# A change to a kernel

A Trainium2 kernel in Tile. Each change is traced through the code before it is run; then its result is given, and at the end why.

## The inputs

From the reference program:

~~~python
kernel_name = 'mk_conv_seq_d4_conv_nhwc64_106bd7'
~~~

The reference program's inputs, by name, type and shape:

~~~text
x: float32 [4, 64, 64, 64]
L0_conv_Wq: float32 [64, 64]
L0_conv_bq: float32 [64]
L0_conv_Wk: float32 [64, 64]
L0_conv_bk: float32 [64]
L0_conv_Wv: float32 [64, 64]
L0_conv_bv: float32 [64]
L0_conv_gamma: float32 [1]
L1_conv_ln1_g: float32 [64]
L1_conv_ln1_b: float32 [64]
L1_conv_pw1_w: float32 [64, 256]
L1_conv_pw1_b: float32 [256]
L1_conv_dw_w: float32 [3, 3, 1, 256]
L1_conv_dw_b: float32 [256]
L1_conv_sca_w: float32 [128, 128]
L1_conv_sca_b: float32 [128]
L1_conv_pw2_w: float32 [128, 64]
L1_conv_pw2_b: float32 [64]
L1_conv_beta: float32 [1, 1, 1, 64]
L1_conv_ln2_g: float32 [64]
L1_conv_ln2_b: float32 [64]
L1_conv_pw3_w: float32 [64, 256]
L1_conv_pw3_b: float32 [256]
L1_conv_pw4_w: float32 [128, 64]
L1_conv_pw4_b: float32 [64]
L1_conv_gamma: float32 [1, 1, 1, 64]
L3_conv_g_W: float32 [64, 32]
L3_conv_g_b: float32 [32]
L3_conv_phi_W: float32 [64, 32]
L3_conv_phi_b: float32 [32]
L3_conv_theta_W: float32 [64, 32]
L3_conv_theta_b: float32 [32]
L3_conv_w_W: float32 [32, 64]
L3_conv_w_b: float32 [64]
L3_conv_gamma: float32 [64]
L3_conv_beta: float32 [64]
~~~

## The kernel

This version passes the check below. Parts that the changes do not touch are left out, as marked.

~~~python
from contextlib import ExitStack
import concourse.bass as bass
import concourse.tile as tile
from concourse import mybir
from concourse.masks import make_identity
from concourse._compat import with_exitstack
F32 = mybir.dt.float32
AF = mybir.ActivationFunctionType
ALU = mybir.AluOpType
AX = mybir.AxisListType
PSUM = bass.MemoryType.PSUM
@with_exitstack
def general_path(ctx: ExitStack, tc: tile.TileContext, a: dict, out: bass.AP):
    nc = tc.nc
    B, H, W, C = a["x"].shape
    N = H * W
    assert (B, H, W, C) == (4, 64, 64, 64)
    EPS1, EPS3 = 1e-6, 1e-3
    const = ctx.enter_context(tc.tile_pool(name="const", bufs=1))
    keep = ctx.enter_context(tc.tile_pool(name="keep", bufs=1))
    big = ctx.enter_context(tc.tile_pool(name="big", bufs=3))
    xp = ctx.enter_context(tc.tile_pool(name="xp", bufs=3))
    wk = ctx.enter_context(tc.tile_pool(name="wk", bufs=8))
    vp = ctx.enter_context(tc.tile_pool(name="vp", bufs=1))
    sm = ctx.enter_context(tc.tile_pool(name="sm", bufs=3))
    pp = ctx.enter_context(tc.tile_pool(name="pp", bufs=2, space=PSUM))
    pa = ctx.enter_context(tc.tile_pool(name="pa", bufs=2, space=PSUM))
    def new_ps():
        return pp.tile([128, 1024], F32, tag="ps", name="ps")
    def new_acc():
        return pa.tile([128, 1024], F32, tag="acc", name="acc")
    def new_wk():
        return wk.tile([128, 1024], F32, tag="wk", name="wk")
    def new_big():
        return big.tile([128, 66 * 66], F32, tag="big", name="big")
    def new_x():
        return xp.tile([128, 32 * 65], F32, tag="x", name="x")[:, 0:2048]
    def new_xp():
        t = xp.tile([128, 32 * 65], F32, tag="x", name="x")
        return t.rearrange("p (w h) -> p w h", h=65)
    mm = nc.tensor.matmul
    act = nc.scalar.activation
    stt = nc.vector.scalar_tensor_tensor
    xr = keep.tile([128, 2, N], F32, name="xr")
    wy = keep.tile([128, 2, W, C], F32, name="wy")
    for bp in range(2):
        src = a["x"][2 * bp : 2 * bp + 2].rearrange("b h w c -> (b h) (w c)")
# ... lines 48 to 50 left out
    ident = const.tile([128, 128], F32, name="ident")
    make_identity(nc, ident)
    jmat = const.tile([128, 128], F32, name="jmat")
# ... lines 54 to 56 left out
    cmat = const.tile([128, 128], F32, name="cmat")
    nc.vector.tensor_sub(cmat, ident, jmat)
    bnmat = const.tile([128, 128], F32, name="bnmat")
    nc.gpsimd.memset(bnmat, 1.0 / (B * N))
    ones = const.tile([128, 64], F32, name="ones")
    nc.gpsimd.memset(ones, 1.0)
    eps1 = const.tile([128, 1], F32, name="eps1")
    nc.gpsimd.memset(eps1, EPS1)
    eps3 = const.tile([128, 1], F32, name="eps3")
# ... lines 66 to 83 left out
    rows = const.tile([n_rows, 128], F32, name="rows")
# ... lines 85 to 97 left out
    vec = const.tile([128, n_rows], F32, name="vec")
    ps = new_ps()
# ... lines 100 to 104 left out
    def V(nm, i=0, lo=0, hi=128):
        k = col[nm] + i
        return vec[lo:hi, k : k + 1]
    gam0 = const.tile([128, 1], F32, name="gam0")
# ... lines 109 to 111 left out
    def bcast_rows(nm):
        n = a[nm].shape[0]
        t = const.tile([128, n], F32, name="bc_" + nm)
        nc.gpsimd.dma_start(
            out=t, in_=a[nm].rearrange("(o n) -> o n", o=1).to_broadcast([128, n])
        )
        return t
# ... lines 119 to 123 left out
    def load2(nm):
        n = a[nm].shape[1]
        t = const.tile([128, n], F32, name="w_" + nm)
        for d in range(2):
            nc.gpsimd.dma_start(out=t[64 * d : 64 * d + 64, :], in_=a[nm])
        return t
# ... lines 130 to 133 left out
    def doubled(nm):
        n = a[nm].shape[1]
        t = const.tile([128, 2, 64], F32, name="d_" + nm)
        if n < 64:
            nc.gpsimd.memset(t, 0.0)
        for d in range(2):
            for e in range(2):
                nc.gpsimd.dma_start(out=t[64 * d : 64 * d + 64, e, 0:n], in_=a[nm])
        return t.rearrange("p e n -> p (e n)")
# ... lines 143 to 146 left out
    sca = const.tile([128, 128], F32, name="sca")
    nc.gpsimd.dma_start(out=sca, in_=a["L1_conv_sca_w"])
    pw2 = const.tile([128, C], F32, name="pw2")
    nc.gpsimd.dma_start(out=pw2, in_=a["L1_conv_pw2_w"])
    pw4 = const.tile([128, C], F32, name="pw4")
    nc.gpsimd.dma_start(out=pw4, in_=a["L1_conv_pw4_w"])
    www = const.tile([128, 65], F32, name="www")
# ... lines 154 to 157 left out
    diag = const.tile([128, 9, 128], F32, name="diag")
    for k in range(9):
        nc.vector.tensor_scalar_mul(diag[:, k, :], ident, V("L1_conv_dw_w", 2 * k))
    pwb = const.tile([128, 2, 2], F32, name="pwb")
# ... lines 162 to 164 left out
        ps = new_ps()
# ... lines 166 to 168 left out
    resb = const.tile([128, 2], F32, name="resb")
# ... lines 170 to 184 left out
    def tok(x, s, j):
        if len(x.shape) == 3:
            return x[64 * s : 64 * s + 64, bass.ts(j, 8), 0:64]
        return x[64 * s : 64 * s + 64, bass.ts(j, 512)]
    def layer0(x):
# ... lines 190 to 198 left out
        v = vp.tile([128, 32, C], F32, tag="v", name="v")
# ... lines 200 to 215 left out
        before = None
        for t in range(33):
            now = None
            if t < 32:
                e = [new_wk() for _ in range(4)]
                nmx = sm.tile([128, 4], F32, tag="nmx", name="nmx")
                sums = sm.tile([128, 4], F32, tag="sums", name="sums")
                vq = sm.tile([128, 4, C], F32, tag="vq", name="vq")
# ... lines 224 to 248 left out
            if now:
                nm = sm.tile([128, 1], F32, tag="nm", name="nm")
                nc.vector.tensor_reduce(nm, nmx, AX.X, ALU.min)
                wr = sm.tile([128, 4], F32, tag="wr", name="wr")
                act(wr, nmx, AF.Exp, bias=nm, scale=-1.0)
                tot = sm.tile([128, 1], F32, tag="tot", name="tot")
                prod = sm.tile([128, 4], F32, tag="prod", name="prod")
                stt(prod, sums, 1.0, wr, ALU.mult, ALU.mult, accum_out=tot)
                rec = sm.tile([128, 1], F32, tag="rec", name="rec")
# ... lines 258 to 288 left out
    def layer1(x):
# ... lines 290 to 316 left out
        ysum = sm.tile([128, 4], F32, tag="ysum", name="ysum")
# ... lines 318 to 347 left out
        ytot = sm.tile([128, 1], F32, tag="ytot", name="ytot")
        nc.vector.tensor_reduce(ytot, ysum, AX.X, ALU.add)
        ps = new_ps()
        mm(ps[:, 0:1], sca, ytot, start=True, stop=True)
        ch = sm.tile([128, 1], F32, tag="ch", name="ch")
        nc.vector.tensor_scalar(ch, ps[:, 0:1], 1.0 / N, V("L1_conv_sca_b"), ALU.mult, ALU.add)
        pw2s = sm.tile([128, C], F32, tag="pw2s", name="pw2s")
# ... lines 355 to 397 left out
    def neg_max(nmr, lhs, rhs, chunks):
        mx = sm.tile([128, 8, 4], F32, tag="mx", name="mx")
# ... lines 400 to 405 left out
        nm = sm.tile([128, 8], F32, tag="nm8", name="nm8")
        nc.vector.tensor_reduce(nm, mx, AX.X, ALU.max, negate=True)
        ps = new_ps()
        nc.tensor.transpose(ps[0:8, 0:128], nm, ident)
        nc.vector.tensor_copy(nmr, ps[0:8, 0:128])
    def layer2(x, b):
# ... lines 412 to 421 left out
        def maxima(ib):
            nmr = sm.tile([8, 128], F32, tag="nmr", name="nmr")
            neg_max(
                nmr,
                lambda r, ic: ko[0:64, bass.ts(ic, 128)],
                lambda r, jc: ko[0:64, bass.ts(jc, 512)],
                range(8 * ib, 8 * ib + 8),
            )
            nc.sync.dma_start(
                out=qm[64:65, bass.ts(ib, 1024)].rearrange("o (t n) -> o t n", t=8), in_=nmr
            )
# ... lines 433 to 480 left out
    def layer3(b):
# ... lines 482 to 502 left out
        gx = vp.tile([128, 32, 33], F32, tag="gx", name="gx")
# ... lines 504 to 519 left out
        def maxima(nb):
            nmr = sm.tile([8, 128], F32, tag="nmr", name="nmr")
# ... lines 522 to 534 left out
        for nb in range(4):
# ... lines 536 to 570 left out
            for r in range(2):
# ... lines 572 to 576 left out
                rec = sm.tile([128, 8], F32, tag="rec8", name="rec8")[p0 : p0 + 64, :]
# ... lines 578 to 592 left out
    def channel_mean(src):
        ps = new_ps()
        for bp in range(2):
            part = sm.tile([128, C], F32, tag="part", name="part")
            nc.vector.tensor_reduce(part, src(bp).rearrange("p w c -> p c w"), AX.X, ALU.add)
            mm(ps[:, 0:C], bnmat, part, start=bp == 0, stop=bp == 1)
        return ps[:, 0:C]
    mean = const.tile([128, C], F32, name="mean")
    nc.vector.tensor_copy(mean, channel_mean(lambda bp: wy[:, bp]))
    def squares(bp):
        nc.vector.tensor_sub(wy[:, bp], wy[:, bp], mean.unsqueeze(1).to_broadcast([128, W, C]))
        t = new_big()[:, 0:N].rearrange("p (w c) -> p w c", c=C)
        act(t, wy[:, bp], AF.Square)
        return t
    scale = const.tile([128, C], F32, name="scale")
    act(scale, channel_mean(squares), AF.Sqrt, bias=eps3)
# ... lines 609 to 621 left out
LO, HI = 1e-26, 1e26
@with_exitstack
def fast_path(ctx: ExitStack, tc: tile.TileContext, a: dict, out: bass.AP, bad):
    nc = tc.nc
    B, H, W, C = a["x"].shape
    N = H * W
    assert (B, H, W, C) == (4, 64, 64, 64)
    EPS1, EPS3 = 1e-6, 1e-3
    const = ctx.enter_context(tc.tile_pool(name="const", bufs=1))
    keep = ctx.enter_context(tc.tile_pool(name="keep", bufs=1))
    big = ctx.enter_context(tc.tile_pool(name="big", bufs=5))
    ep = ctx.enter_context(tc.tile_pool(name="ep", bufs=6))
    tp = ctx.enter_context(tc.tile_pool(name="tp", bufs=2))
    xn = ctx.enter_context(tc.tile_pool(name="xn", bufs=1))
    sm = ctx.enter_context(tc.tile_pool(name="sm", bufs=2))
    pp = ctx.enter_context(tc.tile_pool(name="pp", bufs=3, space=PSUM))
    pa = ctx.enter_context(tc.tile_pool(name="pa", bufs=2, space=PSUM))
    PW = 65
    def new_ps(name="ps"):
        return pp.tile([128, 1024], F32, tag="ps", name=name)
    def new_acc(name="acc"):
        return pa.tile([128, 512], F32, tag="acc", name=name)
    def new_e(name="e"):
        return ep.tile([128, 2048], F32, tag="e", name=name)
    def new_t(name="t"):
        return tp.tile([128, 1024], F32, tag="t", name=name)
    def new_big(name):
        return big.tile([128, 4096], F32, tag="big", name=name)
    def new_pad(name="pad"):
        return big.tile([128, 66 * PW + 2], F32, tag="pad", name=name, bufs=1)
    mm = nc.tensor.matmul
    act = nc.scalar.activation
    stt = nc.vector.scalar_tensor_tensor
    X = keep.tile([128, B, 2048], F32, name="X")
    by_rows = "h (p q w) c -> p h q (w c)"
    rows_x = []
    def fetch_x(b, queues):
        if b % 2 == 0:
            fetch_x.both = new_big("xr")
        t = fetch_x.both[:, bass.ts(b % 2, 2048)].rearrange("p (q n) -> p q n", n=128)
        src = a["x"][b].rearrange(by_rows, p=2, q=16)
        for g in range(2):
            for p in range(2):
                (queues[p] if b == 0 else queues[g]).dma_start(
                    out=t[64 * p : 64 * p + 64, bass.ts(g, 8)], in_=src[p, :, bass.ts(g, 8)]
                )
        rows_x.append(t)
    qk = const.tile([64, 128], F32, name="qk")
# ... lines 670 to 672 left out
    bq = const.tile([64, 1], F32, name="bq")
    nc.sync.dma_start(out=bq, in_=a["L0_conv_bq"].rearrange("(n o) -> n o", o=1))
    gam0 = const.tile([128, 1], F32, name="gam0")
# ... lines 676 to 678 left out
    ident = const.tile([128, 128], F32, name="ident")
    make_identity(nc, ident)
    def blocks(nm, weight, n_out, places, width):
        t = const.tile([128, width], F32, name=nm)
        nc.gpsimd.memset(t, 0.0)
        for s, o in places:
            nc.gpsimd.dma_start(out=t[64 * s : 64 * s + 64, o : o + n_out], in_=a[weight])
        return t
    wv = blocks("wv", "L0_conv_Wv", 64, [(0, 0), (1, 64)], 128)
    def bcast_rows(nm):
        n = a[nm].shape[0]
        t = const.tile([128, n], F32, name="bc_" + nm)
        nc.gpsimd.dma_start(
            out=t, in_=a[nm].rearrange("(o n) -> o n", o=1).to_broadcast([128, n])
        )
        return t
# ... lines 695 to 723 left out
    vec = const.tile([128, n_rows], F32, name="vec")
    for b in range(1, B):
        fetch_x(b, (nc.sync, nc.sync))
    def V(nm, i=0, lo=0, hi=128):
        k = col[nm] + i
        return vec[lo:hi, k : k + 1]
    gb = bcast_rows("L3_conv_g_b")
    pw1 = blocks("pw1", "L1_conv_pw1_w", 256, [(0, 0), (1, 0)], 256)
    sca = const.tile([128, 128], F32, name="sca")
    nc.gpsimd.dma_start(out=sca, in_=a["L1_conv_sca_w"])
    pw2 = const.tile([128, C], F32, name="pw2")
    nc.gpsimd.dma_start(out=pw2, in_=a["L1_conv_pw2_w"])
    pw3 = blocks("pw3", "L1_conv_pw3_w", 256, [(0, 0), (1, 0)], 256)
    pw4 = const.tile([128, C], F32, name="pw4")
# ... lines 738 to 741 left out
    wo = const.tile([128, C], F32, name="wo")
    for k in range(4):
        nc.gpsimd.dma_start(out=wo[32 * k : 32 * k + 32, :], in_=a["L3_conv_w_W"])
    wq = const.tile([128, 128], F32, name="wq")
    bqk = const.tile([128, 1], F32, name="bqk")
    cmat = const.tile([128, 128], F32, name="cmat")
    nc.gpsimd.memset(cmat, 0.0)
    jsel = const.tile([128, 32], F32, name="jsel")
# ... lines 750 to 753 left out
    eps1 = const.tile([128, 1], F32, name="eps1")
    nc.gpsimd.memset(eps1, EPS1)
    eps3 = const.tile([128, 1], F32, name="eps3")
    nc.gpsimd.memset(eps3, EPS3)
    ones = const.tile([128, 64], F32, name="ones")
    nc.gpsimd.memset(ones, 1.0)
    half = const.tile([128, 256], F32, name="half")
    pwb = const.tile([128, 2, 2], F32, name="pwb")
    resb = const.tile([128, 2], F32, name="resb")
    def fold_qk():
        ps = new_ps()
# ... lines 765 to 771 left out
        ps = new_ps()
# ... lines 773 to 781 left out
        ps = new_ps()
# ... lines 783 to 785 left out
        ps = new_ps()
# ... lines 787 to 797 left out
        ps = new_ps()
# ... lines 799 to 811 left out
    sums0 = const.tile([128, B, 32], F32, name="sums0")
    sums2 = const.tile([128, B, 32], F32, name="sums2")
    inv3 = const.tile([128, 2 * B + 1], F32, name="inv3")
    bst = const.tile([128, B, 2, 2, 6], F32, name="bst")
    def load_x(b):
        for g in range(2):
            ps = new_ps()
            for i in range(8):
                nc.tensor.transpose(ps[:, bass.ts(i, 128)], rows_x[b][:, 8 * g + i, :], ident)
            (nc.vector.tensor_copy if g else nc.scalar.copy)(X[:, b, bass.ts(g, 1024)], ps)
            yield 3.0
    def tok(x, s, j):
        return x[64 * s : 64 * s + 64, bass.ts(j, 512)]
    items, due = [], {}
    def at(i, fn):
        due.setdefault(i, []).append(fn)
    class Lane:
        def __init__(self):
            self.now, self.next, self.gens = 0.0, 0.0, []
        def add(self, *gens):
            if not self.gens:
                self.next = self.now
            self.gens += gens
        def step(self):
            try:
                self.next = max(self.next, self.now - 8.0) + next(self.gens[0])
            except StopIteration:
                self.gens.pop(0)
        def tick(self, us):
            self.now += us
            while self.gens and self.next <= self.now:
                self.step()
        def drain(self):
            while self.gens:
                self.step()
# ... lines 847 to 850 left out
    def project0(b):
# ... lines 852 to 856 left out
        for j, w in once if b else ((0, "q"), (0, "v"), (1, "q"), (2, "q"), (1, "v"), (3, "q")):
            ps = new_ps()
            if w == "once":
                for o in range(2):
                    for s in range(2):
# ... lines 862 to 864 left out
                        )
                qs = m.q.rearrange("p (s n) -> p s n", s=2)
                for o in range(2):
                    own, other = slice(64 * o, 64 * o + 64), slice(64 - 64 * o, 128 - 64 * o)
                    n = bass.ts(2 * j + o, 512)
                    nc.vector.tensor_scalar_add(
                        qs[own, :, n], ps[own, :].rearrange("p (s n) -> p s n", s=2), bqk[own, :]
                    )
                    nc.sync.dma_start(out=qs[other, :, n], in_=qs[own, :, n])
            elif w == "q":
                for o in range(0, 128, 64):
                    for s in range(2):
# ... lines 877 to 880 left out
                for s in range(2):
                    nc.vector.tensor_scalar_add(
                        m.q[:, 2048 * s + 512 * j : 2048 * s + 512 * j + 512], ps[:, bass.ts(s, 512)], bqk
                    )
            else:
                for i in range(8):
                    mm(ps[:, bass.ts(i, 128)], x[:, bass.ts(8 * j + i, 128)], wv, start=True, stop=True)
                for s in range(2):
# ... lines 889 to 892 left out
                    )
            yield 3.4
    def layer0(b):
        x, m, first = X[:, b], im[b], len(items)
        tiles = {}
        def scores(t):
            es = [new_e() for _ in range(2)]
            zs = sm.tile([128, 4], F32, tag="zs", name="zs", bufs=4)
            vq = sm.tile([128, C], F32, tag="vq", name="vq", bufs=4)
            for g in range(4):
                ps = new_ps()
                for c in range(2):
                    for r in range(2):
                        rows_ = slice(64 * r, 64 * r + 64)
                        mm(
                            ps[64 * c : 64 * c + 64, bass.ts(r, 512)],
# ... lines 909 to 911 left out
                act(
                    es[g // 2][:, bass.ts(g % 2, 1024)], ps, AF.Exp, bias=SHIFT0,
                    accum_out=zs[:, g : g + 1],
                )
            tiles[t] = es, vq, zs
        def scale(t):
            es, vq, zs = tiles[t]
            tot = sums0[:, b, t : t + 1]
            nc.vector.tensor_reduce(tot, zs, AX.X, ALU.add)
            rec = sm.tile([128, 1], F32, tag="rec", name="rec")
            nc.vector.reciprocal(rec, tot)
            nc.vector.tensor_scalar_mul(vq, m.v[:, t, :], rec)
        def products(p, half):
            accs = [new_acc() for _ in range(2)]
            for t in (2 * p, 2 * p + 1):
                es, vq, _ = tiles[t]
                for g in range(2):
                    for r in range(2):
                        mm(
                            accs[g][64 * r : 64 * r + 64, :], vq,
                            es[half][:, 1024 * g + 512 * r : 1024 * g + 512 * r + 512],
                            start=t == 2 * p, stop=t == 2 * p + 1,
                        )
            for g in range(2):
                cols = bass.ts(2 * half + g, 512)
                stt(
                    (x if p == 15 else m.y)[:, cols], accs[g], gam0,
                    (m.y if p else x)[:, cols], ALU.mult, ALU.add,
                )
        for t in range(32):
            items.append((lambda t=t: scores(t), 3.6))
        for p in range(16):
            for half in range(2):
                at(first + 2 * p + 2 + half, lambda p=p, half=half: products(p, half))
        for t in range(32):
            at(first + t, lambda t=t: scale(t))
    def norm(x, y):
        sq = [new_t("sq"), new_t("sq")]
        for i in range(2):
            act(sq[i], x[:, bass.ts(i, 1024)], AF.Square)
        yield 4.0
        ps = new_ps()
        for i, src in enumerate(((x, x), (sq[0], sq[1]))):
            for j in range(4):
                c = 512 * j if i == 0 else 512 * (j % 2)
                mm(
                    ps[32 * j : 32 * j + 32, bass.ts(i, 512)], jsel, src[j // 2][:, c : c + 512],
                    start=True, stop=True,
                )
        t = new_t()
        act(t[:, 0:512], ps[:, 0:512], AF.Square)
        stt(t[:, 0:512], t[:, 0:512], -1.0, ps[:, 512:1024], ALU.mult, ALU.add)
        yield 5.0
        act(t[:, 0:512], t[:, 0:512], AF.Ln, bias=eps1)
        act(t[:, 512:1024], t[:, 0:512], AF.Exp, scale=-0.5)
        yield 4.0
        for j in range(4):
            for h in range(2):
# ... lines 970 to 973 left out
                )
        yield 14.0
        for jp in range(2):
            cols = bass.ts(jp, 1024)
            nc.vector.tensor_mul(y[:, cols], y[:, cols], x[:, cols])
            yield 1.8
    def layer1(b):
        x = X[:, b]
        def pointwise(ps, w, r, src, j):
            for o in range(0, 128, 64):
                for s in range(2):
                    mm(
                        ps[o : o + 64, bass.ts(s, 512)],
                        w[64 * s : 64 * s + 64, 128 * r + o : 128 * r + o + 64],
                        tok(src, s, j), start=True, stop=True,
                    )
        y = xn.tile([128, 2048], F32, tag="xn", name="xn")
        yield from norm(x, y)
        yg = new_big("yg")
        yw = yg.rearrange("c (s q p h) -> c p q s h", s=2, p=2, h=H)
        ysum = sm.tile([128, 8], F32, tag="ysum", name="ysum")
# ... lines 995 to 1038 left out
        ytot = sm.tile([128, 1], F32, tag="ytot", name="ytot")
        nc.vector.tensor_reduce(ytot, ysum, AX.X, ALU.add)
        yield 5.0
        ps = new_ps()
        mm(ps[:, 0:1], sca, ytot, start=True, stop=True)
        ch = sm.tile([128, 1], F32, tag="ch", name="ch")
        nc.vector.tensor_scalar(ch, ps[:, 0:1], 1.0 / N, V("L1_conv_sca_b"), ALU.mult, ALU.add)
        pw2s = sm.tile([128, C], F32, tag="pw2s", name="pw2s", bufs=1)
# ... lines 1047 to 1060 left out
        z = xn.tile([128, 2048], F32, tag="xn", name="xn")
# ... lines 1062 to 1092 left out
    def layer2(b):
        x, m, first = X[:, b], im[b], len(items)
        xw = x.rearrange("p (w h) -> p w h", h=H)
        m.ph = None
        m.zs = sm.tile([128, 32, 4], F32, tag="zs2", name="zs2")
        es, acc = {}, {}
        quads = ((0, 0), (1, 0), (0, 1), (1, 1))
        def scores(n):
            ib = n // 8
            for jb in range(4 * (n % 8), 4 * (n % 8) + 4):
                ps = new_ps()
                for r, c in quads:
                    rows_ = slice(64 * r, 64 * r + 64)
                    mm(
                        ps[64 * c : 64 * c + 64, bass.ts(r, 512)],
# ... lines 1108 to 1112 left out
                es[n, jb] = e[:, bass.ts(jb % 2, 1024)]
                act(es[n, jb], ps, AF.Exp, bias=SHIFT2, accum_out=m.zs[:, jb, ib : ib + 1])
        def products(n):
            ib = n // 8
            if n % 8 == 0:
                acc[0], acc[1] = new_acc(), new_acc()
            for jb in range(4 * (n % 8), 4 * (n % 8) + 4):
                for r, c in quads:
                    rows_ = slice(64 * r, 64 * r + 64)
                    mm(
                        acc[r][64 * c : 64 * c + 64, :], xw[rows_, jb, :],
                        es[n, jb][rows_, bass.ts(c, 512)], start=jb == 0, stop=jb == 31,
                    )
            if n % 8 == 7:
                if m.ph is None:
                    m.ph = new_big("ph")
                nc.scalar.copy(m.ph[:, 2048:2560], acc[0])
                nc.vector.tensor_add(m.ph[:, 2048:2560], m.ph[:, 2048:2560], acc[1])
        def turn(ib):
            ps = new_ps()
            for i in range(4):
                nc.tensor.transpose(
                    ps[:, bass.ts(i, 128)], m.ph[:, 2048 + 128 * i : 2176 + 128 * i], ident
                )
            nc.vector.tensor_copy(
                m.ph[:, bass.ts(ib, 512)].rearrange("p (r q h) -> p q r h", r=2, q=4),
                ps[:, 0:512].rearrange("p (q r h) -> p q r h", q=4, r=2),
            )
        for n in range(32):
            items.append((lambda n=n: scores(n), 4.6))
            at(first + n + 1, lambda n=n: products(n))
            if n % 8 == 7:
                at(first + n + 2, lambda n=n: turn(n // 8))
    def close2(b):
        x, m = X[:, b], im[b]
        nc.vector.tensor_reduce(sums2[:, b, :], m.zs, AX.X, ALU.add)
        rz = sm.tile([128, 32], F32, tag="rz2", name="rz2")
        nc.vector.reciprocal(rz, sums2[:, b, :])
        for i in range(4):
            d = m.ph[:, bass.ts(i, 512)].rearrange("p (w h) -> p w h", h=H)
            nc.vector.tensor_mul(d, d, rz[:, bass.ts(i, 8)].unsqueeze(2).to_broadcast([128, 8, H]))
            xs = x[:, bass.ts(i, 512)]
            nc.vector.tensor_add(xs, xs, m.ph[:, bass.ts(i, 512)])
            yield 2.0 if i < 3 else 6.0
    wys, early = {}, []
    def open3(b):
        x, m = X[:, b], im[b]
        m.tg = new_big("tg")
        m.th = m.tg[:, 0:1024]
        m.gx = m.tg[:, 1024:2048].rearrange("p (t d) -> p t d", d=32)
        ps = new_ps()
        for nb in range(2):
            for jj in range(2):
                for s in range(2):
                    k = 2 * s + jj
                    mm(
                        ps[32 * k : 32 * k + 32, bass.ts(nb, 512)], thw[64 * s : 64 * s + 64, :],
                        tok(x, s, 2 * nb + jj), start=True, stop=True,
                    )
        nc.vector.tensor_scalar_add(m.th, ps, V("L3_conv_theta_b"))
        yield 3.5
        ps, own = new_ps(), m.tg[:, 2048:3072].rearrange("p (s n) -> p s n", s=2)
        for j in range(4):
            for s in range(2):
                mm(
                    ps[32 * j : 32 * j + 32, bass.ts(s, 512)], phw[64 * s : 64 * s + 64, :],
                    tok(x, s, j), start=True, stop=True,
                )
        nc.vector.tensor_scalar_add(own, ps.rearrange("p (s n) -> p s n", s=2), V("L3_conv_phi_b"))
        keys = m.ph[:, 0:N].rearrange("p (s n) -> p s n", s=2)
        for j in range(4):
            for k in range(4):
                nc.sync.dma_start(
                    out=keys[32 * k : 32 * k + 32, :, bass.ts(j, 512)],
                    in_=own[32 * j : 32 * j + 32, :, :],
                )
        yield 3.5
        ps = new_ps()
        for t in range(16):
            mm(ps[:, bass.ts(t, 64)], x[:, bass.ts(t, 128)], gw, start=True, stop=True)
        for s in range(2):
            nc.vector.tensor_add(
                m.gx[:, bass.ts(s, 16), :],
                ps.rearrange("p (t s d) -> p t s d", s=2, d=32)[:, :, s, :],
                gb.unsqueeze(1).to_broadcast([128, 16, 32]),
            )
        yield 3.5
    def layer3(b):
        m, first, last = im[b], len(items), b == B - 1
        es, st = {}, {}
        def scores(n):
            nb, mc = n // 32, n % 32
            e = es[n] = new_e()
            tiles = [new_ps(), new_ps()]
            for kp in range(2):
                for c in range(2):
                    for i in range(2):
                        rows_ = slice(64 * kp + 32 * i, 64 * kp + 32 * i + 32)
                        mm(
                            tiles[kp][64 * c : 64 * c + 64, bass.ts(i, 512)],
                            m.ph[rows_, 128 * mc + 64 * c : 128 * mc + 64 * c + 64],
                            m.th[rows_, bass.ts(nb, 512)], start=True, stop=True,
                        )
            for kp in range(2):
                act(e[:, bass.ts(kp, 1024)], tiles[kp], AF.Exp)
        def products(n):
            nb, mc = n // 32, n % 32
            e, esum = es[n], m.tg[:, 2048:4096]
            if mc == 0:
                st["y"] = new_acc()
            if mc % 10 == 9 or (last and n >= 62):
                if mc == 9:
                    st["z"] = new_acc("accz")
                for k in range(4):
                    mm(
                        st["z"][32 * k : 32 * k + 32, :], ones[:, 0:32], e[:, bass.ts(k, 512)],
                        start=mc == 9, stop=False,
                    )
            elif mc == 1:
                nc.vector.tensor_add(esum, es[n - 1], e)
            elif mc:
                nc.vector.tensor_add(esum, esum, e)
            if last and n == 63:
                sums()
            for k in range(4):
                mm(
                    st["y"][32 * k : 32 * k + 32, :], m.gx[:, mc, :], e[:, bass.ts(k, 512)],
                    start=mc == 0, stop=mc == 31,
                )
            if mc == 31 and not (last and n == 63):
                st["yz"] = new_t("yz")
                nc.scalar.copy(st["yz"][:, 0:512], st["y"])
        def sums():
            for k in range(4):
                mm(
                    st["z"][32 * k : 32 * k + 32, :], ones[:, 0:32],
                    m.tg[:, 2048 + 512 * k : 2560 + 512 * k], start=False, stop=True,
                )
        def totals(nb):
            sums()
            yz, z = st["yz"], st["z"]
            t = new_t("inv")
            r, d = t[:, 0:512], t[:, 512:1024]
            act(r, z, AF.Ln)
            act(r, r, AF.Exp, scale=-1.0)
            nc.vector.tensor_mul(d, z, r)
            stt(d, d, -2.0, r, ALU.add, ALU.mult, accum_out=inv3[:, 2 * b + nb : 2 * b + nb + 1])
            stt(yz[:, 0:512], d, -1.0, yz[:, 0:512], ALU.mult, ALU.mult)
        def project(yz, ps, c0, cols):
            for k in range(4):
                s, jj = k // 2, k % 2
                mm(
                    ps[64 * s : 64 * s + 64, 512 * jj : 512 * jj + c0], wo[32 * k : 32 * k + 32, :],
                    yz[32 * k : 32 * k + 32, cols], start=True, stop=True,
                )
        def close(nb):
            if b % 2 == 0 and nb == 0:
                wys["pair"] = new_big("wy") if b else new_pad("wy")
            if nb == 0:
                wys[b] = wys["pair"][:, bass.ts(b % 2, 2048)]
            ps = new_ps()
            project(st["yz"], ps, 512, slice(0, 512))
            wy = wys[b][:, bass.ts(nb, 1024)]
            act(wy, ps, AF.Identity, bias=V("L3_conv_w_b"))
            for i in range(2):
                nc.vector.bn_stats(bst[:, b, nb, i, :], wy[:, bass.ts(i, 512)])
        def close_last():
            yz, inv, wy = new_t("yz"), new_t("inv"), wys[b][:, 1024:2048].rearrange("p (j n) -> p j n", j=2)
            for i in range(2):
                r = inv[:, bass.ts(i, 256)]
                act(r, st["z"][:, bass.ts(i, 256)], AF.Ln)
                act(r, r, AF.Exp, scale=-1.0)
            early.append(begin_out(0))
            for i in range(2):
                cols, r, d = bass.ts(i, 256), inv[:, bass.ts(i, 256)], inv[:, 512 + 256 * i : 768 + 256 * i]
                nc.vector.tensor_mul(d, st["z"][:, cols], r)
                k = 2 * b + 1 + i
                stt(d, d, -2.0, r, ALU.add, ALU.mult, accum_out=inv3[:, k : k + 1])
                stt(yz[:, cols], d, -1.0, st["y"][:, cols], ALU.mult, ALU.mult)
                ps = new_ps()
                project(yz, ps, 256, cols)
                act(
                    wy[:, :, cols], ps.rearrange("p (j n) -> p j n", j=2)[:, :, 0:256],
                    AF.Identity, bias=V("L3_conv_w_b"),
                )
            for i in range(2):
                nc.vector.bn_stats(bst[:, b, 1, i, :], wy[:, :, bass.ts(i, 256)])
        for n in range(64):
            items.append((lambda n=n: scores(n), 1.0))
            at(first + n + 2, lambda n=n: products(n))
            if last and n == 63:
                at(first + n + 2, close_last)
            elif n % 32 == 31:
                at(first + n + (2 if n == 63 and b < 2 else 4), lambda n=n: totals(n // 32))
                at(first + n + 8, lambda n=n: close(n // 32))
    conv_from, misc_from, misc_to = {}, {}, {}
    for b in range(B):
        if b:
            misc_to[len(items)] = True
        layer0(b)
        if b + 1 < B:
            gens = [load_x(i) for i in range(1, B)] if b == 0 else []
            misc_from[32 * b + 16] = gens + [project0(b + 1)]
        conv_from[32 * b + 34] = layer1(b)
    misc_from[112] = [features2(0)]
    for b in range(B):
        misc_to[len(items)] = True
        f = len(items)
        layer2(b)
        more = [features2(b + 1)] if b + 1 < B else []
        if b == 0:
            misc_from[f + 16] = more
        else:
            misc_from[f + 3] = [close2(b - 1), open3(b - 1)]
            misc_from[f + 22] = more
# ... lines 1328 to 1333 left out
    def run():
        nc.scalar.preload_act_table_set("natural_log_exp_and_others")
        fold, loads, first = fold_qk(), load_x(0), project0(0)
        next(fold)
        next(loads)
        next(fold)
        next(first)
        next(loads)
        misc.add(first)
        conv_from[3] = setup()
        for i in range(max(max(due) + 1, len(items))):
# ... lines 1345 to 1351 left out
            if i < len(items):
                fn, us = items[i]
                fn()
            for lane in (conv, misc):
                lane.tick(us)
            for fn in due.get(i, []):
                fn()
            for lane in (conv, misc):
                lane.tick(us)
    def begin_out(i):
        b, g = i // 2, i % 2
        ps = new_ps("out")
        for k in range(8):
            mm(
                ps[:, bass.ts(k, 128)], X[:, b, 1024 * g + 128 * k : 1024 * g + 128 * k + 128], ident,
                start=k % 4 == 0, stop=False,
            )
        return ps
    def finish():
        early.append(begin_out(1))
        mv = sm.tile([128, 2], F32, tag="mv", name="mv")
# ... lines 1373 to 1377 left out
        mean = sm.tile([128, 4], F32, tag="mean", name="mean")
        nc.vector.tensor_copy(mean[:, 0:3], acc[:, 0:3])
        stt(mean[:, 3:4], mean[:, 2:3], mean[:, 2:3], mean[:, 1:2], ALU.mult, ALU.add)
        rstd = sm.tile([128, 1], F32, tag="rstd", name="rstd")
        act(rstd, mean[:, 3:4], AF.Ln, bias=eps3)
        act(rstd, rstd, AF.Exp, scale=-0.5)
        mg = sm.tile([128, 1], F32, tag="mg", name="mg")
        stt(mg, mean[:, 0:1], -1.0, V("L3_conv_gamma"), ALU.mult, ALU.mult)
        scale = sm.tile([128, 1], F32, tag="scale", name="scale")
        nc.vector.tensor_mul(scale, rstd, V("L3_conv_gamma"))
        shift = sm.tile([128, 1], F32, tag="shift", name="shift")
# ... lines 1389 to 1393 left out
        def part(i):
            return X[:, i // 2, bass.ts(i % 2, 1024)], wys[i // 2][:, bass.ts(i % 2, 1024)]
        def end_out(i):
            for k in range(8):
                mm(
                    early[i][:, bass.ts(k, 128)], part(i)[1][:, bass.ts(k, 128)], dscale,
                    start=False, stop=k % 4 == 3,
                )
        def store(i, o):
            dst = out[i // 2].rearrange(by_rows, p=2, q=16)[:, :, bass.ts(i % 2, 8)]
            if i < E:
                for p in range(2):
                    nc.sync.dma_start(
                        out=dst[p].rearrange("h q n -> h (q n)"), in_=o[64 * p : 64 * p + 64, 0:1024]
                    )
            else:
                nc.sync.dma_start(out=dst.rearrange("p h q n -> h p (q n)"), in_=o[:, 0:1024])
        def add_shift(i):
            o = new_e("o")
            if i == 0:
                nc.vector.tensor_copy(shifts, acc2[:, 0:128])
            nc.vector.tensor_add(
                o[:, 0:1024].rearrange("p (k n) -> p k n", n=128),
                early[i].rearrange("p (k n) -> p k n", n=128),
                shifts.unsqueeze(1).to_broadcast([128, 8, 128]),
            )
            store(i, o)
        def by_p(x):
            return x.rearrange("c (q p h) -> c q p h", p=2, h=H)
        E, os, pss = len(early), {}, {}
        def add(i):
            os[i] = new_e("o")
            xs, ws = part(i)
            nc.vector.tensor_add(
                os[i][:, 1024:2048].rearrange("c (q h p) -> c q p h", p=2, h=H), by_p(xs), by_p(ws)
            )
        def turn_out(i):
            pss[i] = new_ps()
            for k in range(8):
                nc.tensor.transpose(
                    pss[i][:, bass.ts(k, 128)], os[i][:, 1024 + 128 * k : 1152 + 128 * k], ident
                )
        for i in range(E, 2 * B):
            act(part(i)[1], part(i)[1], AF.Identity, bias=shift, scale=scale)
        end_out(0)
        acc2 = new_acc()
# ... lines 1440 to 1446 left out
        for i in range(E, 2 * B):
# ... lines 1448 to 1450 left out
            if i < 2 * B - 1:
                nc.scalar.copy(os[i][:, 0:1024], pss[i])
            else:
                check_sums(mv)
                nc.vector.tensor_copy(os[i][:, 0:512], pss[i][:, 0:512])
                nc.scalar.copy(os[i][:, 512:1024], pss[i][:, 512:1024])
            store(i, os[i])
    def check_sums(mv):
        vals = [
            (sums0.rearrange("p b t -> p (b t)"), LO, HI),
            (sums2.rearrange("p b t -> p (b t)"), LO, HI),
            (inv3, -1.0 / LO, 0.0),
            (mv[:, 1:2], 0.0, HI),
        ]
        good = sm.tile([128, 4], F32, tag="good", name="good")
        total = 0
        for i, (v, lo, hi) in enumerate(vals):
            n = v.shape[1]
            total += 128 * n
            t = new_t("inside")
            nc.vector.tensor_scalar(t[:, 0:n], v, lo, None, ALU.is_ge)
            stt(t[:, 0:n], v, hi, t[:, 0:n], ALU.is_le, ALU.mult, accum_out=good[:, i : i + 1])
        acc = new_acc()
        mm(acc[0:1, 0:4], ones[:, 0:1], good, start=True, stop=True)
        cnt = sm.tile([1, 1], F32, tag="cnt", name="cnt")
        nc.vector.tensor_reduce(cnt, acc[0:1, 0:4], AX.X, ALU.add)
        nc.vector.tensor_scalar(bad, cnt, -1.0, float(total), ALU.mult, ALU.add)
# ... lines 1478 to 1481 left out
def conv_seq_kernel(ctx: ExitStack, tc: tile.TileContext, a: dict, out: bass.AP):
    nc = tc.nc
    flag = ctx.enter_context(tc.tile_pool(name="flag", bufs=1))
    bad = flag.tile([1, 1], mybir.dt.int32, name="bad")
    fast_path(tc, a, out, bad)
    n_bad = nc.values_load(bad[0:1, 0:1], min_val=0, max_val=1 << 20)
    with tc.If(n_bad > 0):
        general_path(tc, a, out)
_INS = [
# ... lines 1491 to 1494 left out
    "L3_conv_g_W", "L3_conv_g_b", "L3_conv_phi_W", "L3_conv_phi_b", "L3_conv_theta_W", "L3_conv_theta_b",
    "L3_conv_w_W", "L3_conv_w_b", "L3_conv_gamma", "L3_conv_beta",
]
_OUTS = [((4, 64, 64, 64), "float32")]
def kernel(**inputs):
# ... lines 1500 to 1503 left out
    from concourse.bass_utils import run_bass_kernel_spmd as _run
    nc = _bacc.Bacc("TRN2", target_bir_lowering=False, num_devices=1)
    arrays, args = {}, {}
    for name in _INS:
        v = _np.ascontiguousarray(inputs[name])
        arrays[f"in_{name}_dram"] = v
        args[name] = nc.dram_tensor(
            f"in_{name}_dram", v.shape, _mybir.dt.from_np(v.dtype), kind="ExternalInput"
        ).ap()
    outs = [
        nc.dram_tensor(f"out_{i}_dram", shape, _mybir.dt.from_np(_np.dtype(dtype)), kind="ExternalOutput").ap()
# ... lines 1515 to 1521 left out
~~~

## The check

Each version is built for the chip and then run in the instruction-level simulator with its race detector on. The run must end, and the outputs must be finite and agree with the reference within bounds. A version can fail by a data race, a semaphore race, a deadlock, NaN or inf, wrong values, a read of memory that it has not written, or a refusal by the build. The simulator fills memory that was never written with NaN and refuses most reads of bytes that still belong to an earlier tile. Tile gives a tile its slot at its first write; tiles of one tag take their slots in the order in which the code first writes them, while other ready work may be reordered; a deadlock over slots is found when the kernel is built.

## Change 1, to the kernel above

~~~diff
--- before.py
+++ after.py
@@ -867,9 +867,11 @@
                 for o in range(2):
                     own, other = slice(64 * o, 64 * o + 64), slice(64 - 64 * o, 128 - 64 * o)
                     n = bass.ts(2 * j + o, 512)
-                    nc.vector.tensor_scalar_add(
-                        qs[own, :, n], ps[own, :].rearrange("p (s n) -> p s n", s=2), bqk[own, :]
-                    )
+                    src = ps[own, :].rearrange("p (s n) -> p s n", s=2)
+                    if o:
+                        act(qs[own, :, n], src, AF.Identity, bias=bqk[own, :])
+                    else:
+                        nc.vector.tensor_scalar_add(qs[own, :, n], src, bqk[own, :])
                     nc.sync.dma_start(out=qs[other, :, n], in_=qs[own, :, n])
             elif w == "q":
                 for o in range(0, 128, 64):
@@ -949,7 +951,7 @@
         sq = [new_t("sq"), new_t("sq")]
         for i in range(2):
             act(sq[i], x[:, bass.ts(i, 1024)], AF.Square)
-        yield 4.0
+        yield 5.0
         ps = new_ps()
         for i, src in enumerate(((x, x), (sq[0], sq[1]))):
             for j in range(4):
@@ -1155,6 +1157,8 @@
             nc.vector.tensor_add(xs, xs, m.ph[:, bass.ts(i, 512)])
             yield 2.0 if i < 3 else 6.0
     wys, early = {}, []
+    small = {}
+    held = []
     def open3(b):
         x, m = X[:, b], im[b]
         m.tg = new_big("tg")
@@ -1213,20 +1217,26 @@
                             m.ph[rows_, 128 * mc + 64 * c : 128 * mc + 64 * c + 64],
                             m.th[rows_, bass.ts(nb, 512)], start=True, stop=True,
                         )
-            for kp in range(2):
-                act(e[:, bass.ts(kp, 1024)], tiles[kp], AF.Exp)
+            for fn in small.get((first + n, "PE"), []):
+                fn()
+            act(e[:, 0:1024], tiles[0], AF.Exp)
+            held.append(lambda: act(e[:, 1024:2048], tiles[1], AF.Exp))
+            if not (mc == 1 and (nb or last)):
+                held.pop()()
+            for fn in small.get((first + n, "ACT"), []):
+                fn()
         def products(n):
             nb, mc = n // 32, n % 32
             e, esum = es[n], m.tg[:, 2048:4096]
             if mc == 0:
                 st["y"] = new_acc()
-            if mc % 10 == 9 or (last and n >= 62):
-                if mc == 9:
+            if mc in (13, 20, 27 if n < 61 else 29) or (last and n >= 62):
+                if mc == 13:
                     st["z"] = new_acc("accz")
                 for k in range(4):
                     mm(
                         st["z"][32 * k : 32 * k + 32, :], ones[:, 0:32], e[:, bass.ts(k, 512)],
-                        start=mc == 9, stop=False,
+                        start=mc == 13, stop=False,
                     )
             elif mc == 1:
                 nc.vector.tensor_add(esum, es[n - 1], e)
@@ -1242,22 +1252,30 @@
             if mc == 31 and not (last and n == 63):
                 st["yz"] = new_t("yz")
                 nc.scalar.copy(st["yz"][:, 0:512], st["y"])
+                if held:
+                    held.pop()()
         def sums():
             for k in range(4):
                 mm(
                     st["z"][32 * k : 32 * k + 32, :], ones[:, 0:32],
                     m.tg[:, 2048 + 512 * k : 2560 + 512 * k], start=False, stop=True,
                 )
-        def totals(nb):
-            sums()
-            yz, z = st["yz"], st["z"]
-            t = new_t("inv")
+        def invert(cols):
+            t = st["inv"] = st.get("inv") or new_t("inv")
+            act(t[:, cols], st["z"][:, cols], AF.Ln)
+        def invert2(cols):
+            act(st["inv"][:, cols], st["inv"][:, cols], AF.Exp, scale=-1.0)
+        def newton(nb):
+            yz, z, t = st["yz"], st["z"], st.pop("inv")
             r, d = t[:, 0:512], t[:, 512:1024]
-            act(r, z, AF.Ln)
-            act(r, r, AF.Exp, scale=-1.0)
             nc.vector.tensor_mul(d, z, r)
             stt(d, d, -2.0, r, ALU.add, ALU.mult, accum_out=inv3[:, 2 * b + nb : 2 * b + nb + 1])
             stt(yz[:, 0:512], d, -1.0, yz[:, 0:512], ALU.mult, ALU.mult)
+        def totals(nb):
+            sums()
+            invert(slice(0, 512))
+            invert2(slice(0, 512))
+            newton(nb)
         def project(yz, ps, c0, cols):
             for k in range(4):
                 s, jj = k // 2, k % 2
@@ -1265,11 +1283,41 @@
                     ps[64 * s : 64 * s + 64, 512 * jj : 512 * jj + c0], wo[32 * k : 32 * k + 32, :],
                     yz[32 * k : 32 * k + 32, cols], start=True, stop=True,
                 )
-        def close(nb):
+        def open_wy(nb):
             if b % 2 == 0 and nb == 0:
                 wys["pair"] = new_big("wy") if b else new_pad("wy")
             if nb == 0:
                 wys[b] = wys["pair"][:, bass.ts(b % 2, 2048)]
+        def project_half(nb, jj):
+            open_wy(nb)
+            for s in range(2):
+                k = 2 * s + jj
+                mm(
+                    st["z"][64 * s : 64 * s + 64, :], wo[32 * k : 32 * k + 32, :],
+                    st["yz"][32 * k : 32 * k + 32, 0:512], start=True, stop=True,
+                )
+        def take(nb, jj, i):
+            wy = wys[b][:, 1024 * nb + 512 * jj + 256 * i : 1024 * nb + 512 * jj + 256 * i + 256]
+            act(wy, st["z"][:, bass.ts(i, 256)], AF.Identity, bias=V("L3_conv_w_b"))
+            if i:
+                nc.vector.bn_stats(
+                    bst[:, b, nb, jj, :], wys[b][:, 1024 * nb + 512 * jj : 1024 * nb + 512 * jj + 512]
+                )
+        def spread(n):
+            nb = n // 32
+            at(first + n + 4, sums)
+            for m, kind, fn in (
+                (5, "ACT", lambda: invert(slice(0, 256))), (6, "ACT", lambda: invert(slice(256, 512))),
+                (7, "ACT", lambda: invert2(slice(0, 256))), (8, "ACT", lambda: invert2(slice(256, 512))),
+                (9, "ACT", lambda: newton(nb)),
+                (12, "PE", lambda: project_half(nb, 0)), (12, "ACT", lambda: take(nb, 0, 0)),
+                (13, "ACT", lambda: take(nb, 0, 1)),
+                (14, "PE", lambda: project_half(nb, 1)), (14, "ACT", lambda: take(nb, 1, 0)),
+                (15, "ACT", lambda: take(nb, 1, 1)),
+            ):
+                small.setdefault((first + n + m, kind), []).append(fn)
+        def close(nb):
+            open_wy(nb)
             ps = new_ps()
             project(st["yz"], ps, 512, slice(0, 512))
             wy = wys[b][:, bass.ts(nb, 1024)]
@@ -1302,9 +1350,11 @@
             at(first + n + 2, lambda n=n: products(n))
             if last and n == 63:
                 at(first + n + 2, close_last)
+            elif n == 63 and b < 2:
+                at(first + n + 2, lambda: totals(1))
+                at(first + n + 8, lambda: close(1))
             elif n % 32 == 31:
-                at(first + n + (2 if n == 63 and b < 2 else 4), lambda n=n: totals(n // 32))
-                at(first + n + 8, lambda n=n: close(n // 32))
+                spread(n)
     conv_from, misc_from, misc_to = {}, {}, {}
     for b in range(B):
         if b:
@@ -1451,10 +1501,10 @@
             if i < 2 * B - 1:
                 nc.scalar.copy(os[i][:, 0:1024], pss[i])
             else:
-                check_sums(mv)
                 nc.vector.tensor_copy(os[i][:, 0:512], pss[i][:, 0:512])
                 nc.scalar.copy(os[i][:, 512:1024], pss[i][:, 512:1024])
             store(i, os[i])
+        check_sums(mv)
     def check_sums(mv):
         vals = [
             (sums0.rearrange("p b t -> p (b t)"), LO, HI),
~~~

### Trace

1. Hunks in order.
- H1, `project0` "once": for `o == 1` the bias add from PSUM `ps[64:128]` into `qs` moves from VectorE to ScalarE.
- H2, `norm`: `yield 4.0` becomes `5.0`; lane pacing only.
- H3: new Python containers `small`, `held`.
- H4, layer3 `scores`: hooks "PE" and "ACT"; the Exp of `tiles[1]` (tag "ps", 3 slots) into `e[:, 1024:2048]` is held when `mc == 1 and (nb or last)`.
- H5, `products`: direct `z` matmuls at mc 13, 20, 27 or 29; `st["z"]` (tag "acc", 2 slots) taken at mc 13; held Exp released at mc 31.
- H6: `totals` split into `invert`, `invert2`, `newton`; `inv` on tag "t" (2 slots).
- H7: `open_wy`, `project_half` (writes `st["z"]`), `take`, `spread`.
- H8: schedule: `totals`/`close` for n=63, b<2; `spread` otherwise.
- H9: `check_sums(mv)` moves after the last `store`.

2. H1. `act` reads PSUM, writes SBUF, bias `bqk[64:128]`; all three start at partition 64. Identity with a pointer bias is legal for ScalarE. VectorE reads partitions 0-63 and ScalarE 64-127 of the same banks: different quadrants, which the Trainium skill, "PSUM — Partial Sum Buffer", states may be accessed together. The DMA reads the same `qs[own, :, n]` that was written. Closed.

3. H4, is every held Exp released before its reader? Lines 1328-1333 are left out; the term `n == 63 and b < 2` in the schedule and `last` in the hold condition are printed, but whether layer3(b) calls are adjacent is not. Hold at n=33 (any b): item f+33 runs `scores(33)`, then due `products(31)` at `first + 31 + 2`, where `mc == 31` pops it. Reader `products(33)` is at f+35. Good. Hold at n=1, b=3: released only by `products(63)` of b=2 at f2+65, which equals f3+1 if layer3(3) follows layer3(2) directly. The `spread(63)` hooks for b=2 at f2+68..78 are keyed on item index and fire only in layer3 `scores`, so they presume the same adjacency. For b<2, `products(63)` finds `held` empty, guarded by `if held`. Slots "ps": `tiles[1]` of n=33 is released within the same step; `scores(34)` takes two of three. No cycle.

4. H5, are all 32 key blocks counted once in z? nb=0 (n<61): direct at mc 13, 20, 27; `esum` takes mc 0+1 at mc 1, the rest by adds. nb=1: mc 27 is n=59 <61, direct; mc 29 is n=61, so the tuple holds 29, direct; mc 28 is n=60, tuple (13,20,27), added to `esum`. Last: n=62, 63 direct, `sums()` at 63. Each block goes one way only. `start=mc == 13` opens each quadrant k. Sum intact.

5. Lifetime of `st["z"]` under `spread(31)`. `sums` at due f+35; Ln at items f+36, f+37; Exp f+38, f+39; `newton` f+40; `project_half` f+43, f+45; `take` f+43..f+46. The next `st["z"]` is assigned in `products(45)` (mc 13) at due f+47, after item f+46. The name is stable for all uses. For b=2, `spread(63)` closures use b=2's `st`; b=3's z comes at f3+15 = f2+79, after the last `take` at f2+78. Slots "acc": y(nb=1) is first written at `products(32)`, f+34, in the slot freed by the ScalarE copy at f+33; z(nb=1) takes old z's slot after f+46. Two slots suffice in code order.

6. `esum` ordering. `sums` reads `m.tg[:, 2048:4096]` at f+35, and `products(33)` (mc 1) overwrites it, also due at f+35. Registration: `spread(31)` registers at loop n=31, before n=33 registers `products(33)`. So `sums` is traced first, as `totals` at +4 was. Closed.

7. `inv` on tag "t". `st.get("inv") or new_t("inv")`: first call allocates; the second evaluates the truth value of a tile, a Python matter the Trainium skill does not say; `close`-style code elsewhere tests `m.ph is None`. This remains a small build risk. Writes: Ln into columns 0:256 and 256:512 before Exp and before `newton` reads 0:512; `d` 512:1024 is written by `tensor_mul` before its read. `pop` resets it. Slots: `yz` live f+33 to f+45, `inv` f+36 to f+40: both slots. A third "t" user in that window would be `norm` or left-out code; its position is in lines not printed. For the last image: `yz`, `inv` of `spread(31)` end at f3+45, well before `close_last`. For b=2: `yz` f2+65 to f2+77; b=3's first `yz` at f3+33.

8. `project_half`, the new PSUM writes. With jj=0: s=0 uses `wo[0:32]`, `yz[0:32]` (row tile at 0) into `z[0:64, 0:512]`; s=1 uses `wo[64:96]` (row tile at 64) into `z[64:128, 0:512]`. `z` is [128, 512] fp32, one bank. Two row tiles write one bank back to back, in different quadrants. The skill's PSUM page quotes that different row tiles may not access the same bank at once, while its measured collisions are for one bank × quadrant. The old `project` does k=0 (rows 0, `ps[0:64, 0:512]`) and k=2 (rows 64, `ps[64:128, 0:512]`) into one bank, with k=1 between, and `pointwise` keeps row tiles on separate banks. Quadrant sets here are {0,1} against {2,3}, disjoint, so by the bank × quadrant rule there is no collision. Across jj: jj=1 (rows 32, 96) rewrites the same quadrants, but `take(nb,0,0)` and `take(nb,0,1)` read z between, so jj=1 waits on ScalarE reads that wait on jj=0. Ordered.

9. Values of `project_half`/`take`. Old layout: `ps[64s.., 512jj..]` = `wo[k]ᵀ yz[k]`, k=2s+jj, stored to `wy[:, 1024nb+512jj+…]`. New: same k, copied in halves of 256 to `1024*nb + 512*jj + 256*i`. `start=True` overwrites z after `newton`'s `tensor_mul` read it. `bn_stats` into `bst[:, b, nb, jj]` after i=1 covers both halves. `yz` is scaled at f+40, before f+43.

10. `open_wy` now runs twice for nb=0 (jj=0 and jj=1). For b=0: jj=0 calls `new_pad("wy")`, sets `wys[0]`; `take(0,0,·)` writes columns 0:512 of that tile. At f+45 jj=1 again meets `b % 2 == 0 and nb == 0`: a second `new_pad("wy")` replaces `wys["pair"]` and `wys[0]`. Columns 512:1024 go into the new tile; columns 0:512 of the new tile are never written. Does it deadlock on `bufs=1`? The first tile's last accessor is `bn_stats` at f+44, before the new tile's first write at f+45, so it is released. For b=2 the same happens with `new_big`: the first tile is freed at f+44, one extra slot wanted only in turn. In `finish`, `end_out(0)` reads `part(0)[1]` = `wys[0][:, 0:1024]`, k=0 columns 0:128. These bytes, in the single "pad" slot, belong to the first "wy" tile. The simulator refuses that read. For b=2, `act(part(4)[1], …)` reads `wys[2][:, 0:1024]`, traced before `end_out(0)`: columns 0:512 unwritten under that tile. Odd b only re-slices the same pair.

11. H9. `check_sums` only reads `sums0`, `sums2`, `inv3`, `mv`; all `inv3` columns are still written by `newton` and `close_last`. Moving it later changes nothing.

12. Weighing. The double allocation in step 10 is certain on every schedule and leaves columns 0:512 of `wys[0]` and `wys[2]` unwritten in the tiles read by `finish`; the first symptom should be a refused read of another tile's bytes. Possible earlier stops are the truth test in step 7, a slot cycle on "t", or a bank finding in step 8, none shown by printed lines. The forecast is a stale read.

Verdict before the run: it reads memory that it has not written, or goes out of bounds (chance of passing: 3 in 100).

### Result

The version read memory that it had not written, or went out of bounds.

~~~text
RuntimeError: Attempt to read data for sbuf tensor wy_11190 (id: 1019) accessed memory that's potentially conflicting with
  - wy_11148 (line 651, id: 1016)
~~~

## Trying a fix

Step 10 already found this. `wy_11148` (id 1016, line 651, the body of `new_pad`) is the tile taken at `jj == 0`; `wy_11190` (id 1019) is its replacement from `jj == 1`. A repair must take the pair once, so only the first half may call `open_wy`.

~~~diff
--- before.py
+++ after.py
@@ -1290,5 +1290,6 @@
                 wys[b] = wys["pair"][:, bass.ts(b % 2, 2048)]
         def project_half(nb, jj):
-            open_wy(nb)
+            if jj == 0:
+                open_wy(nb)
             for s in range(2):
                 k = 2 * s + jj
~~~

The hook for `jj == 0` precedes every `take` of its `nb`, so all four takes now fill one tile, for the pad pair and the big pair alike; `close(1)` allocates nothing. The build accepted the schedule, and one tile fewer per pair eases the slots. What remains is a fault hidden behind the first: a wrong value or a race in the split `z` matmuls or the held Exp. Step 4's count and step 5's lifetimes speak against it. Chance of passing: 90 in 100.

The patched version passed the check.

The run confirms that one allocation per pair removes the refused read, and no fault hidden behind it showed; the patched version was not run on a chip. This cures the fault and gives up nothing of the change. "Only the first half may call `open_wy`" is too strict: a guard inside `open_wy` against a second allocation would serve too. No run tested the split `z` matmuls or the held Exp alone.

## Why change 1 failed

The deciding rule is the checker's, as the message shows: most reads of bytes that still belong to an earlier tile are refused, and this was one of them. A second tile at the same bytes does not inherit what was written under the first.

Before the change, the allocation stood in `close`, which ran once for each image with `nb == 0`, so its guard held once per image pair.

On a chip (not run), the named pair would likely read correct values, since the single slot still holds the `jj == 0` results at the same columns. The b=2 pair uses tag "big" with 5 slots and would read foreign data only if the second tile landed in another slot.

The trace in hindsight. Step 10 decided it, naming the double `new_pad("wy")` and the stale columns 0:512.

Steps 3 and 5 assumed that layer3(3) directly follows layer3(2), which rests on left-out lines. Step 7's slot count on "t" also left unprinted users open.

The result settles step 7's two questions: the build accepted `st.get("inv") or new_t("inv")` and found no slot deadlock. Step 10's second instance, b=2, is not the pair reported and is gone in the patched version. Step 8's two row tiles writing one bank remain in the patched version; that simulator pass settles nothing about the chip.

To carry over. When code that allocates a tile and rebinds its name is moved to a place that runs more often, count the calls that meet the allocation's guard. Then check that every column read later through that name was written in the tile that the name then holds.
